# A change to a kernel

A Trainium2 kernel in raw Bass. Each change is traced through the code before it is run; then its result is given, and at the end why.

## The inputs

From the reference program:

~~~python
kernel_name = 'mk_adaln_d1_jaxref_r8_0dc757'
~~~

The reference program's inputs, by name, type and shape:

~~~text
L0_attn_x: float32 [8, 512, 256]
L0_attn_w_in: float32 [1280, 256]
L0_attn_w_out: float32 [256, 256]
L0_ffn_w_gate_up: float32 [2048, 256]
L0_ffn_w_proj: float32 [256, 1024]
L0_c: float32 [8, 256]
L0_wmod: float32 [256, 1536]
~~~

## The kernel

This version passes the check below. Parts that the changes do not touch are left out, as marked.

~~~python
import numpy as np
import concourse.bass as bass
from concourse import mybir
from contextlib import ExitStack
def adaln_attention_ffn_kernel(nc, x, w_in, w_out, w_gate_up, w_proj, c, wmod, gate_rows, out):
    fp32, fp16, bf16, i32 = mybir.dt.float32, mybir.dt.float16, mybir.dt.bfloat16, mybir.dt.int32
    ALU, ACT, AX = mybir.AluOpType, mybir.ActivationFunctionType, mybir.AxisListType
    P = 128
    B, S, D = x.shape
    HID = w_gate_up.shape[0] // 2
    NT = S // P
    NC = D // P
    NM = w_in.shape[0] // P
    NH = HID // P
    HEADS, CHUNK, GROUP = 16, 64, 64
# ... lines 16 to 30 left out
    with ctx:
        def sb(name, shape, dt=fp32):
            return ctx.enter_context(nc.sbuf_tensor(name, shape, dt))
        def sem(name):
            return ctx.enter_context(nc.semaphore(name))
        x_all = sb("x_all", [P, B, NT, D])
        ident = sb("ident", [P, P])
        ident16 = sb("ident16", [P, P], bf16)
# ... lines 39 to 42 left out
        win_hi = sb("win_hi", [P, NC, NM * P], fp16)
        win_lo = sb("win_lo", [P, NC, NM * P], fp16)
# ... lines 45 to 49 left out
        cols_p = sb("cols_p", [P, B, NM])
# ... lines 51 to 55 left out
        WU, WP = 2 * HID // P * D, D // P * HID
        WUNIT = 2 * S
# ... lines 58 to 64 left out
        row_peak = sb("row_peak", [P, NM])
        row_bits = sb("row_bits", [P, NM], i32)
        row_scale = sb("row_scale", [P, NM], i32)
        row_unscale = sb("row_unscale", [P, NM], i32)
        row_out = sb("row_out", [P, NM])
# ... lines 70 to 75 left out
        w_peak = sb("w_peak", [P, 1])
# ... lines 77 to 88 left out
        h2 = ffn_in[:, 1].rearrange("p (c s) -> p c s", s=S)
        h2_hi = ffn_in[:, 2, 0:S].bitcast(fp16).rearrange("p (c s) -> p c s", s=S)
        h2_lo = ffn_in[:, 2, S:2 * S].bitcast(fp16).rearrange("p (c s) -> p c s", s=S)
        now_h1 = sb("now_h1", [P, 2 * NC])
        now_p = sb("now_p", [P, NM])
# ... lines 94 to 106 left out
        QH = P // HD
# ... lines 108 to 126 left out
        def unit_raw(u, k):
            n = UNITS[u]
            at = n * WUNIT + k * S if n < 4 else WU + k * HID + (n - 4) * S
            return wraw[:, at:at + S].bitcast(bf16)
        def unit_space(at):
            return hidden_all[:, at // (6 * S), at % (6 * S):at % (6 * S) + S].bitcast(bf16)
        w_bf = [unit_space(at * S) for at in (0, 1, 2, 3, 8, 9)]
        wmag = [unit_raw(u, 0) for u in range(4)] + [unit_space(at * S) for at in (10, 11)]
        wscale = [unit_raw(u, 1) for u in range(6)]
        def unit_target(u, k):
# ... lines 137 to 139 left out
            first = 4 * (n - 4) + 2 * k
            return wprojT[:, first:first + 2, :].rearrange("p t d -> p (t d)")
        wmod_sb = ffn_in[:, :, :].rearrange("p a b -> p (a b)").rearrange("p (n m) -> p n m", m=6 * D)
        win = recur[:, :, :].rearrange("p a b -> p (a b)")[:, 0:NM * D].rearrange("p (m d) -> p m d", d=D)
# ... lines 144 to 147 left out
        ring = [ctx.enter_context(nc.psum_tensor(f"ring{n}", [P, S], fp32)) for n in range(4)]
        turn = [ctx.enter_context(nc.psum_tensor(f"turn{n}", [P, S], fp32)) for n in range(NC)]
        rows = [ctx.enter_context(nc.psum_tensor(f"rows{n}", [P, S], fp32)) for n in range(2)]
# ... lines 151 to 166 left out
        wraw_ps, wbf_ok, wmag_ok = sem("wraw_ps"), sem("wbf_ok"), sem("wmag_ok")
        wmean_ps, wscale_ok = sem("wmean_ps"), sem("wscale_ok")
        tern_ok, wsum_ps, wT_ok = sem("tern_ok"), sem("wsum_ps"), sem("wT_ok")
        scales_ps, nowf_first = sem("scales_ps"), sem("nowf_first")
        wpk_ok, wpk_ps = sem("wpk_ok"), sem("wpk_ps")
# ... lines 172 to 174 left out
        h1_act, h1_ok, h2_act, h2_ok = sem("h1_act"), sem("h1_ok"), sem("h2_act"), sem("h2_ok")
        proj_ps, proj_read = sem("proj_ps"), sem("proj_read")
# ... lines 177 to 179 left out
        qsum_ps, qms_ok, seed_ok, newton, qrs_ok, qrs_ps, q_scaled = (
            sem("qsum_ps"), sem("qms_ok"), sem("seed_ok"), sem("newton"), sem("qrs_ok"), sem("qrs_ps"), sem("q_scaled"))
        qwide_ok = sem("qwide_ok")
        y_ok, wo_ps, x1_ok, wga_ok = sem("y_ok"), sem("wo_ps"), sem("x1_ok"), sem("wga_ok")
        gate_ps, up_ps, silu_ok, hid_ok = sem("gate_ps"), sem("up_ps"), sem("silu_ok"), sem("hid_ok")
        hi_ok, lo_ok = sem("hi_ok"), sem("lo_ok")
        h2_last = sem("h2_last")
        gram_ps, hms_ok, hrs_ok = sem("gram_ps"), sem("hms_ok"), sem("hrs_ok")
        down_ps, f_scaled, out_ok, last_out = sem("down_ps"), sem("f_scaled"), sem("out_ok"), sem("last_out")
        WIN_ORDER = (A, K, V, G, Q)
        win_bank = ring[0:4] + rows[0:1]
        mod_bank = (rows[0], rows[1], rows[1])
        last_bank = rows[0:2] + ring[2:4]
        STEPS = 4
        LAST_TILES = ((0, 2), (2, 1), (3, 1))
        T2_AT = 6
        QSUM_AT = 0
        XN_AT, XN_TILES = 7, 2
        GATE_AT = (1, 2, 4)
        WIDEN_AT = 6
# ... lines 200 to 206 stand in the diff
            def load_wmod(n):
                sp.dma_start(wmod_sb[:, :, n * S:(n + 1) * S],
                             wmod[:, n * S:(n + 1) * S].rearrange("(n p) m -> p n m", p=P)).then_inc(wmod_in[n], 16)
            sp.dma_start(c_sb[:, :], c).then_inc(c_in, 16)
            sp.dma_start(win[:, :, :], w_in.rearrange("(n p) m -> p n m", p=P)).then_inc(win_in, 16)
            load_wmod(0)
            sp.dma_start(x_all[:, 0], x[0].rearrange("(n p) m -> p n m", p=P)).then_inc(x_in[0], 16)
            load_wmod(1)
            load_wmod(2)
            sp.dma_start(wraw[:, 0:WU].rearrange("p (n m) -> p n m", m=D),
                         w_gate_up.rearrange("(n p) m -> p n m", p=P)).then_inc(wu_in, 16)
            sp.dma_start(x_all[:, 1], x[1].rearrange("(n p) m -> p n m", p=P)).then_inc(x_in[1], 16)
            sp.dma_start(wraw[:, WU:].rearrange("p (n m) -> p n m", m=HID),
                         w_proj.rearrange("(n p) m -> p n m", p=P)).then_inc(wp_in, 16)
            sp.dma_start(wout[:, :, :], w_out.rearrange("(n p) m -> p n m", p=P)).then_inc(wout_in, 16)
            for b in range(2, B):
                sp.dma_start(x_all[:, b], x[b].rearrange("(n p) m -> p n m", p=P)).then_inc(x_in[b], 16)
            for n in range(2):
                sp.wait_ge(gc_ok, n + 1)
                sp.dma_start(gate_rows[n], gclamp[:, n]).then_inc(gates_stored, 16)
# ... lines 227 to 234 left out
            for n, (first, count) in enumerate(LAST_TILES):
                at = slice(first, first + count)
                sp.wait_ge(last_out, n + 1)
                sp.dma_start(x_rows[B - 1][:, at], x_all[:, B - 1, at]).then_inc(stored, 16)
# ... lines 239 to 252 left out
        def _(pool):
# ... lines 254 to 262 left out
            pool.affine_select(out=ident[:, :], in_=ones[:, :], compare_op=ALU.is_equal, fill=0.0, base=0,
# ... lines 264 to 271 left out
            for g in range(P // GROUP):
                at = slice(g * GROUP, (g + 1) * GROUP)
                pool.wait_ge(blocks_ok, g + 1)
                pool.memset(block_mean[at, at], 0.5 / GROUP).then_inc(blocks_ok, 1)
# ... lines 276 to 280 left out
            def query_norm(b):
# ... lines 282 to 284 left out
                for k in range(3):
                    at = n0 + 1 + k * STEPS
                    pool.wait_ge(newton, at)
                    pool.tensor_tensor(nt_a[:, :], q_rs[:, :], q_rs[:, :], ALU.mult).then_inc(newton, 1)
                    pool.wait_ge(newton, at + 1)
                    pool.tensor_tensor(nt_b[:, :], nt_a[:, :], q_nms[:, :], ALU.mult).then_inc(newton, 1)
                    pool.wait_ge(newton, at + 2)
                    pool.tensor_tensor(nt_a[:, :], nt_b[:, :], newton_add[:, :].to_broadcast([P, QN]), ALU.add).then_inc(newton, 1)
                    pool.wait_ge(newton, at + 3)
# ... lines 294 to 340 left out
        def _(act):
            act.wait_ge(c_in, 16)
            act.activation(c_act[:, :], c_sb[:, :], ACT.Silu).then_inc(c_silu, 1)
            act.wait_ge(row_scales, 1)
            for kind in WIN_ORDER:
                m = 2 * kind + 1
                act.activation(win[:, m, :], win[:, m, :], ACT.Copy,
                               scale=row_scale[:, m:m + 1].bitcast(fp32)).then_inc(win_scaled[1], 1)
            def mod_rows(n):
                act.wait_ge(mod_ps, n + 1)
                act.activation(mod[:, 2 * n:2 * n + 2, :].rearrange("b k d -> b (k d)"), mod_bank[n][0:B, :],
                               ACT.Copy).then_inc(mod_ok, 1)
            def win_high(j):
                kind = WIN_ORDER[j]
                act.wait_ge(win_ps, j + 1)
                act.activation(win_hi[:, :, 2 * kind * P:2 * (kind + 1) * P].rearrange("p c (m k) -> p m c k", k=P),
                               win_bank[j][:, :].rearrange("p (m c k) -> p m c k", c=NC, k=P),
                               ACT.Copy).then_inc(winhi_ok, 1)
            def round_unit(u, banks):
# ... lines 360 to 365 stand in the diff
                act.wait_ge(wmean_ps, u + 1)
                for k in range(2):
                    ins = act.activation(wscale[u][:, k * S:(k + 1) * S], banks[k][:, :], ACT.Copy)
                ins.then_inc(wscale_ok, 1)
            def store_unit(u):
                act.wait_ge(wsum_ps, u + 1)
                for k in range(2):
                    ins = act.activation(unit_target(u, k), TARGET_BANKS[u][k][:, :], ACT.Copy)
                ins.then_inc(wT_ok, 1)
            def modulate_half(h, hh, hh_hi, now, done):
                act.activation(hh[:, h], turn[h][:, :], ACT.Identity, bias=now[:, NC + h:NC + h + 1],
                               scale=now[:, h:h + 1]).then_inc(done, 1)
                act.activation(hh_hi[:, h], turn[h][:, :], ACT.Identity, bias=now[:, NC + h:NC + h + 1],
                               scale=now[:, h:h + 1]).then_inc(done, 1)
            def take(now, table, b, done):
                act.activation(now[:, :], row_of(table, b), ACT.Copy).then_inc(done, 1)
            def modulate1(b):
                if not isinstance(b, int) or b > 0:
                    take(now_h1, cols_h1, b, nowh_ok)
# ... lines 385 to 388 left out
            def evacuate(b, n):
                m = ORDER[n]
                kind, h = m // NC, m % NC
                act.wait_ge(proj_ps, b * NM + n + 1)
                src, scale = ring[n % 4][:, :], now_p[:, m:m + 1]
                if kind == A:
                    ins = act.activation(decay[:, h], src, ACT.Tanh, bias=one_col[:, 0:1], scale=scale)
                elif kind == K:
                    ins = act.activation(kv[:, h], src, ACT.Tanh, scale=scale)
                elif kind == V:
                    ins = act.activation(v_t[:, h], src, ACT.Copy, scale=scale)
                elif kind == G:
                    ins = act.activation(gate[:, h], src, ACT.Tanh, scale=scale)
                else:
                    act.activation(q_sq[:, h], src, ACT.Square, scale=scale)
                    ins = act.activation(q_t[:, h], src, ACT.Copy, scale=scale)
                ins.then_inc(proj_read, 1)
# ... lines 406 to 408 left out
            def projections(b, f):
                take_projection_scales(b)
                for n in range(NM):
                    evacuate(b, n)
                    if T2_AT - 1 <= n < T2_AT - 1 + NC:
                        if n == T2_AT - 1:
                            act.wait_ge(nowf_ok, f + 1)
                            act.wait_ge(t2_ps, f + 1)
                        modulate_half(n - T2_AT + 1, h2, h2_hi, now_f, h2_act)
            def query_ms(b):
                act.wait_ge(qsum_ps, b + 1)
                act.activation(q_nms[:, :], rows[0][:, 0:QN], ACT.Identity, bias=one_col[:, 2:3], scale=-0.5 / HD)
                act.activation(q_ms[:, :], rows[0][:, 0:QN], ACT.Identity, bias=one_col[:, 1:2],
                               scale=1.0 / HD).then_inc(qms_ok, 1)
            def query_widen(b):
                act.wait_ge(qrs_ok, b + 1)
                act.activation(q_rs_wide[:, :].rearrange("p (q e) -> p q e", e=HD),
                               q_rs[:, :].unsqueeze(2).to_broadcast([P, QN, HD]), ACT.Copy).then_inc(qwide_ok, 1)
            def silu(f, m):
                act.wait_ge(gate_ps, f * NH + m + 1)
                act.activation(silu_g[:, m % 2], ring[2 * ((m + 1) % 2)][:, :], ACT.Silu,
                               scale=now_f[:, 2 * NC:2 * NC + 1]).then_inc(silu_ok, 1)
            def high(f, m):
                act.wait_ge(hid_ok, f * NH + m + 1)
                act.activation(hid_hl[:, m, :, 0], hid[:, m].rearrange("p (t c) -> p t c", c=P),
                               ACT.Copy).then_inc(hi_ok, 1)
# ... lines 435 to 442 stand in the diff
                        high(f, m - 1)
                    if m == QSUM_AT and b is not None:
                        query_ms(b)
                    if m == WIDEN_AT and b is not None:
                        query_widen(b)
                high(f, NH - 1)
                if following is not None:
                    modulate1(following)
                if not isinstance(f, int) or f < B - 1:
                    act.wait_ge(hid_ok, (f + 1) * NH)
                    act.wait_ge(hms_ok, f + 1)
                    take(now_f, cols_f, f + 1, nowf_ok)
            mod_rows(0)
            for j in range(5):
                win_high(j)
            act.wait_ge(cols_ok, 1)
            modulate1(0)
            mod_rows(1)
            act.wait_ge(cols_ok, 2)
            take_projection_scales(0)
            for n in range(NM):
# ... lines 464 to 481 stand in the diff
                evacuate(1, n)
            scale_unit(3, rows)
# ... lines 484 to 507 stand in the diff
            ffn(0, 1, 2, first=True)
            with act.Fori(2, B - 1) as i:
                projections(i, i - 1)
                ffn(i - 1, i, i + 1)
            projections(B - 1, B - 2)
            ffn(B - 2, B - 1)
            act.wait_ge(nowf_ok, B)
            act.wait_ge(t2_ps, B)
            modulate_half(0, h2, h2_hi, now_f, h2_act)
            ffn(B - 1)
        @block.vector
        def _(dve):
            own = [0]
            def link(ins):
                own[0] += 1
                ins.then_inc(v_setup, 1)
                dve.wait_ge(v_setup, own[0])
            def exp_to_scale(dst, bits, k):
                link(nc.vector.tensor_scalar(dst, bits, -1.0, (k + 254) * EXP1, ALU.mult, ALU.add))
            def modulation_peaks(n):
                k_c, k_s = (CA, CB)[n], (SA, SB)[n]
                link(dve.tensor_scalar(mod[:, k_c], mod[:, k_c], 1.0, None, ALU.add))
                dve.tensor_reduce(peak[:, 2 * n:2 * n + 1], mod[:, k_c], AX.X, ALU.max, apply_absolute_value=True)
                link(dve.tensor_reduce(peak[:, 2 * n + 1:2 * n + 2], mod[:, k_s], AX.X, ALU.max,
                                       apply_absolute_value=True))
                dve.tensor_tensor(peak_diag[:, 2 * n:2 * n + 2], ident[0:B, 0:B].unsqueeze(1).to_broadcast([B, 2, B]),
                                  peak[:, 2 * n:2 * n + 2].unsqueeze(2).to_broadcast([B, 2, B]),
                                  ALU.mult).then_inc(peak_ok, 1)
            def modulation_powers(n):
                dve.wait_ge(peaks_ps, n + 1)
                link(dve.tensor_copy(modT[:, 4 * n:4 * n + 4, :].rearrange("p k b -> p (k b)"), rows[1][:, 0:4 * B]))
                link(dve.tensor_copy(peaks[:, 2 * n:2 * n + 2, :].rearrange("p k b -> p (k b)"),
                                     rows[1][:, 4 * B:6 * B]))
# ... lines 541 to 548 left out
            dve.tensor_copy(ident16[:, :], ident[:, :])
            for k in range(2):
                dve.tensor_scalar(pick[:, k], ident[:, :], (1.0 + k) / HID, None, ALU.mult)
            dve.wait_ge(cT_ps, 1)
            dve.tensor_copy(cT[:, :, :].rearrange("p n b -> p (n b)"), turn[0][:, 0:NC * B]).then_inc(cT_ok, 1)
            dve.wait_ge(win_in, 16)
            link(dve.tensor_reduce(row_peak[:, :], win[:, :, :], AX.X, ALU.max, apply_absolute_value=True))
# ... lines 556 to 566 left out
            def ln_combine(k, b, tiles=range(NT)):
# ... lines 568 to 574 left out
                at = slice(tiles[0], tiles[-1] + 1)
                dve.tensor_scalar(var_eps[:, k, at], meanvar[:, k, at, 1], LN_EPS, None,
# ... lines 577 to 588 left out
            def low_parts(n, hh, hh_hi, hh_lo, act_done, done, halves=range(NC)):
                for h in halves:
                    dve.wait_ge(act_done, (n * NC + h + 1) * 2)
                    dve.tensor_tensor(hh_lo[:, h], hh[:, h], hh_hi[:, h], ALU.subtract).then_inc(done, 1)
            def recurrence_prefix(b, halves=range(NC)):
                for h in halves:
                    dve.wait_ge(proj_read, b * NM + h + 1)
# ... lines 596 to 603 left out
            def key_value(b):
                for h in range(NC):
                    dve.wait_ge(proj_read, b * NM + 5 + h)
# ... lines 607 to 623 left out
            def gate_memory(b, h):
                if h == 0:
                    dve.wait_ge(proj_read, b * NM + 8)
# ... lines 627 to 635 left out
            def query_scale(b):
                dve.wait_ge(proj_read, b * NM + NM)
                for h in range(NC):
                    dve.wait_ge(qrs_ps, b * NC + h + 1)
                    dve.tensor_tensor(q_t[:, h], turn[h][:, :], q_t[:, h], ALU.mult).then_inc(q_scaled, 1)
# ... lines 641 to 653 left out
            def first_residual(b, halves=range(2)):
                for n in halves:
                    dve.wait_ge(wo_ps, b * 2 + n + 1)
                    xs = x_of(b)[:, 2 * n:2 * n + 2]
                    dve.tensor_tensor(xs, xs, ring[2 + n][:, :].rearrange("p (t d) -> p t d", d=D),
                                      ALU.add).then_inc(x1_ok, 1)
            def second_ln(b):
                dve.wait_ge(x1_ok, 2 * b + 2)
                dve.memset(tick[0:1, 0:1], 0.0)
                ln_statistics(1, b)
            def hidden(f, m):
                dve.wait_ge(silu_ok, f * NH + m + 1)
                dve.wait_ge(up_ps, f * NH + m + 1)
                dve.scalar_tensor_tensor(hid[:, m], ring[2 * ((m + 1) % 2) + 1][:, :],
# ... lines 668 to 673 left out
            def hidden_squares(f, tiles=range(NT)):
                for t in tiles:
                    if t % 2 == 0:
                        dve.wait_ge(gram_ps, f * 2 + t // 2 + 1)
                    gram = ring[t // 2][:, (t % 2) * 2 * P:(t % 2 + 1) * 2 * P]
# ... lines 679 to 689 left out
            def scale_ffn(f):
                dve.wait_ge(hrs_ok, f + 1)
                for t in range(NT):
                    if t % 2 == 0:
                        dve.wait_ge(down_ps, f * NT + t + 2)
                    scale_tile(f, t, rows[t // 2][:, (t % 2) * D:(t % 2 + 1) * D])
# ... lines 696 to 703 left out
            link(dve.tensor_scalar(row_out[:, A * NC:(G + 1) * NC], row_unscale[:, A * NC:(G + 1) * NC].bitcast(fp32),
                                   0.5, None, ALU.mult))
            normalise(0, 0, xn1)
            modulation_powers(0)
            for h in range(NC):
                dve.tensor_tensor(cols_h1[:, :, h], modT[:, 2 + h], s1, ALU.mult)
                link(dve.tensor_tensor(cols_h1[:, :, NC + h], modT[:, h], s1, ALU.mult))
            dve.tensor_copy(now_h1[:, :], cols_h1[:, 0]).then_inc(cols_ok, 1)
            dve.tensor_tensor(cols_p[:, :, :], row_out[:, :].unsqueeze(1).to_broadcast([P, B, NM]),
                              u1.unsqueeze(2).to_broadcast([P, B, NM]), ALU.mult).then_inc(cols_ok, 1)
            def win_low(j):
                kind = WIN_ORDER[j]
                at = slice(2 * kind * P, 2 * (kind + 1) * P)
                dve.wait_ge(winhi_ok, j + 1)
                dve.tensor_tensor(win_lo[:, :, at].rearrange("p c (m k) -> p m c k", k=P),
                                  win_bank[j][:, :].rearrange("p (m c k) -> p m c k", c=NC, k=P),
                                  win_hi[:, :, at].rearrange("p c (m k) -> p m c k", k=P),
                                  ALU.subtract).then_inc(winlo_ok, 1)
            for j in range(3):
                win_low(j)
# ... lines 724 to 734 stand in the diff
                dve.tensor_tensor(mag, mag, w, ALU.subtract).then_inc(tern_ok, 1)
            def ffn_tiles(f, b=None, following=None, first=False):
                for m in range(NH):
                    hidden(f, m)
                    if m == 0 and b is not None:
                        query_seed(b)
                        gate_memory(b, 0)
                    if m in GATE_AT and b is not None:
                        n = 1 + GATE_AT.index(m)
                        if n == 2:
                            gate_memory(b, 1)
                        else:
                            gate_value(n // 2)
                    if m == GW_AT and b is not None:
                        gate_weights(b)
# ... lines 750 to 755 stand in the diff
                    if following is not None and m == XN_AT:
                        normalise(0, following, xn1, range(XN_TILES))
                low(f, NH - 1)
                if following is not None:
                    normalise(0, following, xn1, range(XN_TILES, NT))
            def step(b, f, last=False):
                if not last:
                    first_ln(b + 1)
                first_residual(f)
                second_ln(f)
                normalise(1, f, xn2)
                recurrence_prefix(b)
                low_parts(f, h2, h2_hi, h2_lo, h2_act, h2_ok)
                recurrence(b)
                ffn_tiles(f, b, None if last else b + 1)
                query_scale(b)
                combine(b)
                if not last:
                    hidden_squares(f)
                    low_parts(b + 1, h1, h1_hi, h1_lo, h1_act, h1_ok)
                    scale_ffn(f)
            def scale_peak():
                dve.wait_ge(wpk_ps, 1)
                dve.tensor_reduce(w_peak1[:, :], ring[1][0:1, 128:256], AX.X, ALU.max).then_inc(wpk_ok, 1)
            def hidden_powers():
                dve.wait_ge(wpk_ps, 2)
                dve.tensor_copy(w_peak_all[:, :], ring[1][:, 256:257]).then_inc(wpk_ok, 1)
                dve.wait_ge(wpk_ok, 3)
                link(dve.tensor_tensor(bound[:, 2], peaks[:, 2], peaks[:, 3], ALU.add))
                link(dve.tensor_scalar(bound[:, 2], bound[:, 2], w_peak_all[:, 0:1], N_LN * N_LN * TERN_MAX, ALU.mult, ALU.mult))
                link(dve.tensor_scalar(bound[:, 2], bound[:, 2], 2.0 ** -14, None, ALU.max))
                link(dve.tensor_scalar(bound_bits[:, 2], bound[:, 2].bitcast(i32), EXP_MASK, None, ALU.bitwise_and))
                exp_to_scale(pow2[:, 2], bound_bits[:, 2], 6)
                sG = pow2[:, 2].bitcast(fp32)
                link(dve.tensor_tensor(hid_scale[:, :], sG, sG, ALU.mult))
                link(dve.tensor_tensor(hid_scale2[:, :], hid_scale[:, :], hid_scale[:, :], ALU.mult))
                dve.tensor_copy(cols_f[:, :, 2 * NC], u2)
                dve.tensor_tensor(cols_f[:, :, 2 * NC + 1], u2, hid_scale[:, :], ALU.mult)
# ... lines 794 to 800 stand in the diff
            recurrence(0)
# ... lines 802 to 813 stand in the diff
                dve.tensor_tensor(cols_f[:, :, h], modT[:, 6 + h], s2, ALU.mult)
                dve.tensor_tensor(cols_f[:, :, NC + h], modT[:, 4 + h], s2, ALU.mult).then_inc(cols_ok, 1)
            query_scale(0)
            dve.wait_ge(gates_in[0], 16)
# ... lines 818 to 835 stand in the diff
                dve.wait_ge(x_in[b], 16)
            ffn_tiles(0, 1, 2, first=True)
            query_scale(1)
            combine(1)
            hidden_squares(0)
            low_parts(2, h1, h1_hi, h1_lo, h1_act, h1_ok)
            dve.wait_ge(gates_in[1], 16)
            scale_ffn(0)
            with dve.Fori(2, B - 1) as i:
                step(i, i - 1)
            step(B - 1, B - 2, last=True)
            f = B - 1
            for n in range(2):
                tiles = range(2 * n, 2 * n + 2)
                first_residual(f, (n,))
                dve.wait_ge(x1_ok, 2 * f + n + 1)
                for t in tiles:
                    ln_tile(1, f, t)
                ln_combine(1, f, tiles)
# ... lines 855 to 860 left out
            for dst in (h2, h2_hi):
                dve.tensor_scalar(dst[:, 1], turn[1][:, :], now_f[:, 1:2], now_f[:, NC + 1:NC + 2],
                                  ALU.mult, ALU.add).then_inc(h2_last, 1)
            low_parts(f, h2, h2_hi, h2_lo, h2_act, h2_ok, range(1))
            dve.wait_ge(h2_last, 2)
            dve.tensor_tensor(h2_lo[:, 1], h2[:, 1], h2_hi[:, 1], ALU.subtract).then_inc(h2_ok, 1)
# ... lines 867 to 870 left out
            for first, count in LAST_TILES:
                for t in range(first, first + count):
                    dve.wait_ge(down_ps, f * NT + t + 1)
                    scale_tile(f, t, last_bank[t][:, 0:D])
                dve.wait_ge(f_scaled, f * NT + first + count)
                xs = x_all[:, f, first:first + count]
                dve.tensor_tensor(xs, xs, ffn_g[:, first:first + count], ALU.add).then_inc(last_out, 1)
        @block.tensor
        def _(pe):
            pe.wait_ge(ident_ok, 1)
            pe.wait_ge(c_silu, 1)
            for h in range(NC):
                mm = pe.transpose(turn[0][:, h * B:(h + 1) * B], c_act[:, h * P:(h + 1) * P], ident[0:B, 0:B])
            mm.then_inc(cT_ps, 1)
            pe.wait_ge(cT_ok, 1)
            def modulation(n):
                pe.wait_ge(wmod_in[n], 16)
                for h in range(NC):
                    mm = pe.matmul(mod_bank[n][0:B, :], cT[:, h, :], wmod_sb[:, h, n * S:(n + 1) * S],
                                   start=(h == 0), stop=(h == NC - 1))
                mm.then_inc(mod_ps, 1)
            def turn_win(j):
                for which in range(2):
                    pe.wait_ge(win_scaled[which], j + 1)
                for k in range(4):
                    m, h = 2 * WIN_ORDER[j] + k // 2, k % 2
                    mm = pe.transpose(win_bank[j][:, k * P:(k + 1) * P], win[:, m, h * P:(h + 1) * P], ident[:, :])
                mm.then_inc(win_ps, 1)
            def turn_modulation(n):
                pe.wait_ge(peak_ok, n + 1)
                for i, k in enumerate(((SA, CA), (SB, CB))[n]):
                    for h in range(NC):
                        at = (2 * i + h) * B
                        pe.transpose(rows[1][:, at:at + B], mod[:, k, h * P:(h + 1) * P], ident[0:B, 0:B])
                pe.matmul(rows[1][:, 4 * B:6 * B], ones[0:B, :],
                          peak_diag[:, 2 * n:2 * n + 2, :].rearrange("b k c -> b (k c)"),
                          start=True, stop=True).then_inc(peaks_ps, 1)
            def turn_tokens(src, done, tiles=range(NT)):
                for h in range(NC):
                    for t in tiles:
                        mm = pe.transpose(turn[h][:, t * P:(t + 1) * P], src[:, t, h * P:(h + 1) * P], ident[:, :])
                if tiles[-1] == NT - 1:
                    mm.then_inc(done, 1)
# ... lines 914 to 919 left out
            def project_tile(b, n):
                m, k = ORDER[n], 0
                for h in range(NC):
                    if n == 0:
                        pe.wait_ge(h1_ok, b * NC + h + 1)
                    w_hi, w_lo = win_hi[:, h, m * P:(m + 1) * P], win_lo[:, h, m * P:(m + 1) * P]
                    for w, r in ((w_hi, h1_hi), (w_hi, h1_lo), (w_lo, h1_hi)):
                        mm = pe.matmul(ring[n % 4][:, :], w, r[:, h, :], start=(k == 0), stop=(k == 5))
                        k += 1
                mm.then_inc(proj_ps, 1)
            def project(b, f):
                pe.wait_ge(hms_ok, b - 1)
                for n in range(NM):
                    if n == T2_AT:
                        ln_turn2(f)
                    if n >= 4:
                        pe.wait_ge(proj_read, b * NM + n - 3)
                    elif n >= 2:
                        pe.wait_ge(x1_ok, f * 2 + n - 1)
                    project_tile(b, n)
            def query_sums(b):
                pe.wait_ge(proj_read, b * NM + NM)
                for j in range(NT):
                    for h in range(NC):
                        at = (j * NC + h) * QH
                        mm = pe.matmul(rows[0][:, at:at + QH], q_sq[:, h, j * P:(j + 1) * P], head_sum[:, :],
                                       start=True, stop=True)
                mm.then_inc(qsum_ps, 1)
            def query_spread(b):
                pe.wait_ge(qwide_ok, b + 1)
                for h in range(NC):
                    for j in range(NT):
                        at = (j * NC + h) * P
                        mm = pe.transpose(turn[h][:, j * P:(j + 1) * P], q_rs_wide[:, at:at + P], ident[:, :])
                    mm.then_inc(qrs_ps, 1)
            def output_projection(b):
                for t in range(NT):
                    for h in range(NC):
                        if t == 0:
                            pe.wait_ge(y_ok, b * NC + h + 1)
                            if h == 0:
                                pe.wait_ge(wga_ok, b + 1)
                        mm = pe.matmul(ring[2 + t // 2][:, (t % 2) * D:(t % 2 + 1) * D], q_t[:, h, t * P:(t + 1) * P],
                                       wout_ga[:, h, :], start=(h == 0), stop=(h == NC - 1))
                    if t % 2:
                        mm.then_inc(wo_ps, 1)
            def gate_up(f, m, b=None):
                if m < 2 and b is not None:
                    pe.wait_ge(proj_read, b * NM + 8 + 2 * m)
# ... lines 969 to 971 left out
                for which, done in ((0, gate_ps), (1, up_ps)):
                    k, at = 0, (which * NH + m) * P
                    for h in range(NC):
                        if m == 0 and which == 0:
                            pe.wait_ge(h2_ok, f * NC + h + 1)
                        for r in (h2_hi, h2_lo):
                            mm = pe.matmul(ring[2 * ((m + 1) % 2) + which][:, :], wguT[:, h, at:at + P], r[:, h, :],
                                           start=(k == 0), stop=(k == 3))
                            k += 1
                    mm.then_inc(done, 1)
            def square_sums(n):
                for t in (2 * n, 2 * n + 1):
                    for m in range(NH):
                        mm = pe.matmul(ring[n][:, (t % 2) * 2 * P:(t % 2 + 1) * 2 * P], hid_hl[:, m, t, 0],
                                       hid_hl[:, m, t].rearrange("p k c -> p (k c)"),
                                       start=(m == 0), stop=(m == NH - 1))
                mm.then_inc(gram_ps, 1)
            def down_part(f, t, m, dst):
                for part in range(2):
                    mm = pe.matmul(dst, hid_hl[:, m, t, part], wprojT[:, m, :],
                                   start=(m == 0 and part == 0), stop=(m == NH - 1 and part == 1))
                if m == NH - 1:
                    mm.then_inc(down_ps, 1)
            def down(f, tiles, parts=range(NH)):
                for t in tiles:
                    for m in parts:
# ... lines 998 to 1000 left out
                        down_part(f, t, m, rows[t // 2][:, (t % 2) * D:(t % 2 + 1) * D])
            def turn_unit(u, banks):
                n = UNITS[u]
                pe.wait_ge(wu_in if n < 4 else wp_in, 16)
                for k in range(2):
                    for j in range(4):
                        if n < 4:
                            at = n * WUNIT + j * D + k * P
                        else:
                            at = WU + (j % 2) * HID + (4 * (n - 4) + 2 * k + j // 2) * P
                        mm = pe.transpose(banks[k][:, j * P:(j + 1) * P], wraw[:, at:at + P], ident[:, :])
                mm.then_inc(wraw_ps, 1)
            def mean_unit(u, banks):
                pe.wait_ge(wmag_ok, u + 1)
                for k in range(2):
                    mm = pe.matmul(banks[k][:, :], block_mean[:, :], wmag[u][:, k * S:(k + 1) * S], start=True, stop=True)
                mm.then_inc(wmean_ps, 1)
            def sum_unit(u):
                pe.wait_ge(tern_ok, u + 1)
                for k in range(2):
                    bank, at = TARGET_BANKS[u][k], slice(k * S, (k + 1) * S)
                    pe.matmul(bank[:, :], ident16[:, :], w_bf[u][:, at], start=True, stop=False)
                    mm = pe.matmul(bank[:, :], ident16[:, :], wmag[u][:, at], start=False, stop=True)
                mm.then_inc(wsum_ps, 1)
            def gather_scales():
                pe.wait_ge(tern_ok, 4)
# ... lines 1027 to 1033 stand in the diff
                query_spread(b)
                down(f, (0, 1))
                pe.wait_ge(q_scaled, b * NC + NC)
                ln_turn1(b + 1)
                square_sums(0)
                square_sums(1)
                down(f, (2, 3))
            modulation(0)
            for j in range(2):
                turn_win(j)
            turn_modulation(0)
            for j in range(2, 4):
                turn_win(j)
            pe.wait_ge(mod_ok, 1)
            turn_win(4)
            ln_turn1(0)
            pe.wait_ge(cols_ok, 1)
            modulation(1)
            pe.wait_ge(sel_ok, 2)
            pe.wait_ge(blocks_ok, 3)
            pe.wait_ge(mod_ok, 2)
            for n in range(NM):
                if n < 4 or n == 8:
                    pe.wait_ge(winlo_ok, 5 if n == 8 else n + 1)
                if n >= 4:
                    pe.wait_ge(proj_read, n - 3)
                project_tile(0, n)
                if n == 2:
                    pe.wait_ge(winlo_ok, 5)
                    turn_unit(0, rows)
                elif n == 5:
                    pe.wait_ge(wbf_ok, 2)
                    turn_unit(1, rows)
            pe.wait_ge(proj_read, 8)
            mean_unit(0, ring[2:4])
            mean_unit(1, turn)
            pe.wait_ge(wbf_ok, 4)
            query_sums(0)
            pe.wait_ge(wscale_ok, 2)
            ln_turn1(1)
            turn_unit(2, ring[0:2])
            modulation(2)
            pe.wait_ge(wout_in, 16)
            for h in range(NC):
                for m in range(NC):
                    mm = pe.transpose(ring[2][:, h * D + m * P:h * D + (m + 1) * P], wout[:, m, h * P:(h + 1) * P],
                                      ident[:, :])
            mm.then_inc(wout_ps, 1)
            pe.wait_ge(qms_ok, 1)
            pe.wait_ge(mod_ok, 3)
            mean_unit(2, rows)
            pe.wait_ge(h1_act, 2 * NC * 2)
            turn_unit(3, turn)
            pe.wait_ge(wbf_ok, 6)
            for n in range(2):
                project_tile(1, n)
            pe.wait_ge(wscale_ok, 3)
            turn_modulation(1)
            pe.wait_ge(woutT_ok, 1)
            project_tile(1, 2)
            pe.wait_ge(wbf_ok, 8)
            query_spread(0)
            project_tile(1, 3)
            pe.wait_ge(cols_ok, 2 + NC)
            mean_unit(3, rows)
# ... lines 1099 to 1138 stand in the diff
                    else:
                        pe.wait_ge(wT_ok, 5)
                    sum_unit(4 + SUM_AT.index(m))
            pe.wait_ge(wT_ok, 6)
            ffn_out(0, 1)
            output_projection(1)
            def attend_and_expand(b):
                project(b, b - 1)
                for m in range(NH):
                    gate_up(b - 1, m, b)
                    if m == QSUM_AT:
                        query_sums(b)
            with pe.Fori(2, B - 1) as i:
                attend_and_expand(i)
                ffn_out(i - 1, i)
                output_projection(i)
            attend_and_expand(B - 1)
            query_spread(B - 1)
            down(B - 2, (0, 1))
            output_projection(B - 1)
# ... lines 1159 to 1202 left out
~~~

## The check

Each version is built for the chip and then run in the instruction-level simulator with its race detector on. The run must end, and the outputs must be finite and agree with the reference within bounds. A version can fail by a data race, a semaphore race, a deadlock, NaN or inf, wrong values, a read of memory that it has not written, or a refusal by the build. The simulator fills memory that was never written with NaN and refuses most reads of bytes that still belong to an earlier tile.

## Change 1, to the kernel above

~~~diff
--- before.py
+++ after.py
@@ -200,7 +200,7 @@
         GW_AT = 6
         LN_AT = 2
         TERN_AT, SUM_AT = (1, 3), (3, 5)
-        TARGET_BANKS = (rows, rows, turn, turn, rows, rows)
+        TARGET_BANKS = (rows, turn, rows, turn, rows, rows)
         block = ctx.enter_context(nc.Block())
         @block.sync
         def _(sp):
@@ -360,6 +360,7 @@
                 act.wait_ge(wraw_ps, u + 1)
                 for k in range(2):
                     act.activation(w_bf[u][:, k * S:(k + 1) * S], banks[k][:, :], ACT.Copy).then_inc(wbf_ok, 1)
+            def magnitude(u):
                 act.wait_ge(wbf_ok, 2 * u + 2)
                 act.activation(wmag[u], w_bf[u], ACT.Abs, scale=2.0).then_inc(wmag_ok, 1)
             def scale_unit(u, banks):
@@ -435,8 +436,8 @@
             def ffn(f, b=None, following=None, first=False):
                 for m in range(NH):
                     silu(f, m)
-                    if first and m == 0:
-                        scale_unit(5, turn)
+                    if first and m < 2:
+                        scale_unit(4 + m, turn)
                     if first and m in SUM_AT:
                         store_unit(4 + SUM_AT.index(m))
                     if m >= 1:
@@ -464,18 +465,22 @@
                 evacuate(0, n)
                 if n == 3:
                     round_unit(0, rows)
+                    magnitude(0)
                 elif n == 6:
                     round_unit(1, rows)
+                    magnitude(1)
             scale_unit(0, ring[2:4])
             scale_unit(1, turn)
             query_ms(0)
             modulate1(1)
             mod_rows(2)
             round_unit(2, ring[0:2])
+            magnitude(2)
             scale_unit(2, rows)
             act.wait_ge(wout_ps, 1)
             act.activation(woutT[:, :, :].rearrange("p c m -> p (c m)"), ring[2][:, :], ACT.Copy, scale=0.5).then_inc(woutT_ok, 1)
             round_unit(3, turn)
+            magnitude(3)
             take_projection_scales(1)
             query_widen(0)
             for n in range(4):
@@ -484,24 +489,24 @@
             for n in range(4, 6):
                 evacuate(1, n)
             store_unit(0)
-            for n in range(6, 8):
+            store_unit(1)
+            for n in range(6, 9):
                 evacuate(1, n)
-            store_unit(1)
             store_unit(2)
-            for n in range(8, NM):
-                evacuate(1, n)
+            evacuate(1, 9)
+            store_unit(3)
             act.wait_ge(gc_ok, 2)
             act.wait_ge(peaks_ps, 2)
             round_unit(4, rows)
-            store_unit(3)
             act.wait_ge(cols_ok, 2 + NC)
             act.activation(now_f[:, 0:2 * NC], cols_f[:, 0, 0:2 * NC], ACT.Copy).then_inc(nowf_first, 1)
             act.wait_ge(nowf_first, 1)
             act.wait_ge(t2_ps, 1)
             for h in range(NC):
                 modulate_half(h, h2, h2_hi, now_f, h2_act)
-            scale_unit(4, rows)
-            round_unit(5, rows)
+            round_unit(5, ring[2:4])
+            magnitude(4)
+            magnitude(5)
             act.wait_ge(cols_ok, 2 + NC + 1)
             act.activation(now_f[:, 2 * NC:], cols_f[:, 0, 2 * NC:], ACT.Copy).then_inc(nowf_ok, 1)
             act.wait_ge(nowf_ok, 1)
@@ -724,11 +729,13 @@
             low_parts(0, h1, h1_hi, h1_lo, h1_act, h1_ok)
             for j in range(3, 5):
                 win_low(j)
-            def ternary(u):
-                w, mag, scl = w_bf[u], wmag[u], wscale[u]
+            def compare(u):
+                mag, scl = wmag[u], wscale[u]
                 dve.wait_ge(wscale_ok, u + 1)
                 link(dve.tensor_scalar(scl, scl, SCALE_MIN, None, ALU.max))
                 link(dve.tensor_tensor(mag, mag, scl, ALU.is_gt))
+            def ternary(u):
+                w, mag, scl = w_bf[u], wmag[u], wscale[u]
                 link(dve.tensor_tensor(mag, mag, scl, ALU.mult))
                 link(dve.scalar_tensor_tensor(mag.bitcast(i32), w.bitcast(i32), SIGNS, mag.bitcast(i32),
                                               ALU.bitwise_and, ALU.bitwise_or))
@@ -750,6 +757,7 @@
                     if first and m == LN_AT:
                         first_ln(following)
                     if first and m in TERN_AT:
+                        compare(4 + TERN_AT.index(m))
                         ternary(4 + TERN_AT.index(m))
                     if m >= 1:
                         low(f, m - 1)
@@ -794,7 +802,7 @@
                 dve.tensor_scalar(cols_f[:, :, 2 * NC + 2], hid_scale2[:, :], RMS_EPS, None, ALU.mult).then_inc(cols_ok, 1)
             def peak_of_scales():
                 dve.wait_ge(scales_ps, 1)
-                dve.tensor_reduce(w_peak[:, :], ring[0][:, 0:64], AX.X, ALU.max).then_inc(wpk_ok, 1)
+                dve.tensor_reduce(w_peak[:, :], ring[1][:, 0:64], AX.X, ALU.max).then_inc(wpk_ok, 1)
             recurrence_prefix(0)
             dve.wait_ge(x_in[1], 16)
             first_ln(1)
@@ -802,12 +810,15 @@
             for h in range(NC):
                 gate_half(0, h)
             normalise(0, 1, xn1)
+            compare(0)
             query_seed(0)
             ternary(0)
+            compare(1)
             ternary(1)
             low_parts(1, h1, h1_hi, h1_lo, h1_act, h1_ok)
             dve.wait_ge(mod_ok, 3)
             modulation_peaks(1)
+            compare(2)
             ternary(2)
             modulation_powers(1)
             for h in range(NC):
@@ -818,18 +829,18 @@
             dve.wait_ge(woutT_ok, 1)
             gate_weights(0)
             combine(0)
+            compare(3)
             ternary(3)
             first_residual(0)
             second_ln(0)
+            peak_of_scales()
             recurrence_prefix(1, range(1))
             normalise(1, 0, xn2)
-            peak_of_scales()
             recurrence_prefix(1, range(1, NC))
             scale_peak()
-            low_parts(0, h2, h2_hi, h2_lo, h2_act, h2_ok, range(1))
             key_value(1)
-            low_parts(0, h2, h2_hi, h2_lo, h2_act, h2_ok, range(1, NC))
             hidden_powers()
+            low_parts(0, h2, h2_hi, h2_lo, h2_act, h2_ok)
             for h in range(NC):
                 memory_scan(1, h)
             for b in range(2, B):
@@ -1027,7 +1038,7 @@
                 for u in range(4):
                     for j in range(8):
                         at = (u * 8 + j) * 2
-                        mm = pe.matmul(ring[0][:, at:at + 2], wscale[u][:, j * P:(j + 1) * P], ident16[:, 0:P:GROUP],
+                        mm = pe.matmul(ring[1][:, at:at + 2], wscale[u][:, j * P:(j + 1) * P], ident16[:, 0:P:GROUP],
                                        start=True, stop=True)
                 mm.then_inc(scales_ps, 1)
             def ffn_out(f, b):
@@ -1099,40 +1110,44 @@
             for n in range(4, 6):
                 pe.wait_ge(proj_read, NM + n - 3)
                 project_tile(1, n)
+            output_projection(0)
             pe.wait_ge(wscale_ok, 4)
             sum_unit(0)
+            sum_unit(1)
             for n in range(6, 8):
                 pe.wait_ge(proj_read, NM + n - 3)
+                pe.wait_ge(x1_ok, n - 5)
                 project_tile(1, n)
+            pe.wait_ge(proj_read, NM + 6)
+            gather_scales()
+            project_tile(1, 8)
             pe.wait_ge(wT_ok, 1)
-            sum_unit(1)
+            sum_unit(2)
+            pe.wait_ge(wpk_ok, 1)
+            project_tile(1, 9)
+            pe.wait_ge(wT_ok, 2)
+            sum_unit(3)
+            pe.wait_ge(wT_ok, 3)
+            turn_unit(4, rows)
             pe.wait_ge(proj_read, NM + 8)
-            output_projection(0)
-            sum_unit(2)
-            for n in range(8, NM):
-                project_tile(1, n)
-            pe.wait_ge(wT_ok, 2)
-            turn_unit(4, rows)
-            pe.wait_ge(wT_ok, 3)
-            sum_unit(3)
+            turn_unit(5, ring[2:4])
             pe.wait_ge(proj_read, NM + NM)
-            gather_scales()
+            pe.transpose(ring[1][0:1, 128:256], w_peak[:, :], ident[:, :]).then_inc(wpk_ps, 1)
             pe.wait_ge(wT_ok, 4)
             ln_turn2(0)
-            pe.wait_ge(wpk_ok, 1)
-            pe.transpose(ring[1][0:1, 128:256], w_peak[:, :], ident[:, :]).then_inc(wpk_ps, 1)
-            mean_unit(4, rows)
-            pe.wait_ge(wscale_ok, 5)
-            turn_unit(5, rows)
             pe.wait_ge(wpk_ok, 2)
             pe.matmul(ring[1][:, 256:257], ones[0:1, :], w_peak1[:, :], start=True, stop=True).then_inc(wpk_ps, 1)
+            pe.wait_ge(wbf_ok, 12)
             for m in range(NH):
                 if m == 1:
                     pe.wait_ge(wpk_ok, 3)
                 gate_up(0, m, 1)
                 if m == 0:
+                    mean_unit(4, turn)
+                    query_sums(1)
+                elif m == 1:
+                    pe.wait_ge(wscale_ok, 5)
                     mean_unit(5, turn)
-                    query_sums(1)
                 elif m in SUM_AT:
                     if m == SUM_AT[0]:
                         pe.wait_ge(qms_ok, 2)
~~~

### Trace

1. Hunks in order.
   - TARGET_BANKS: unit 1 moves from `rows` to `turn`, unit 2 from `turn` to `rows`.
   - ACT: `magnitude(u)` is split from `round_unit` (wbf_ok, wmag_ok).
   - ACT `ffn`: scale_unit(4) at m=0 and scale_unit(5) at m=1, both from `turn`.
   - ACT main: the stores, evacuate(1, 6..9) and round_unit(5, ring[2:4]) are reordered.
   - DVE: `compare` is split from `ternary`. peak_of_scales reads ring[1] and moves earlier. low_parts(0, h2) moves after hidden_powers.
   - PE: gather_scales writes ring[1]. output_projection(0) moves ahead of `pe.wait_ge(wscale_ok, 4)`. The sum_unit, turn_unit and mean_unit calls are reordered, with new waits on x1_ok, NM+6 and wbf_ok 12.

2. TARGET_BANKS. sum_unit(0) writes rows after wscale_ok 4, which follows ACT's reads in `scale_unit(3, rows)`. sum_unit(1) writes turn. The last reader of turn is query_scale(0) on DVE, and combine(0) follows it on the y_ok path that output_projection(0) awaits. sum_unit(2) needs rows back: `pe.wait_ge(wT_ok, 1)` covers store_unit(0). sum_unit(3) needs turn: wT_ok 2 covers store_unit(1). turn_unit(4, rows) waits wT_ok 3. ln_turn2(0) waits wT_ok 4. All of these close.

3. `magnitude`. `act.wait_ge(wbf_ok, 2 * u + 2)` travels with the Abs. For units 4 and 5 the waits are 10 and 12. Both roundings are issued earlier on ACT, so both counts arrive. mean_unit still waits wmag_ok u+1. Closed.

4. `compare`/`ternary`. Each `link` waits on its own v_setup count, so mag is complete before the later multiply. With query_seed(0) between compare(0) and ternary(0), nothing printed writes mag[0]. Closed.

5. output_projection(0), the moved block. It writes `ring[2 + t // 2]`, so t=0,1 go to ring[2] and t=2,3 to ring[3]. What did those banks hold? `project_tile` writes `ring[n % 4]`: project_tile(1, 2) filled ring[2] and project_tile(1, 3) filled ring[3]. Their readers are ACT's evacuate(1, 2) and evacuate(1, 3), which raise proj_read to NM+3 and NM+4, that is 13 and 14 with NM=10.

6. PE waits between those tiles and the new write. After project_tile(1, 2): wbf_ok 8, then query_spread(0) waits qwide_ok 1. After project_tile(1, 3): cols_ok 4, then wmag_ok 4 inside mean_unit(3). The loop waits `proj_read, NM + n - 3`: 11 for n=4 and 12 for n=5. Then output_projection(0) waits y_ok 1, wga_ok 1 and y_ok 2. None of the proj_read values reaches 13 or 14.

7. Could one of the other semaphores imply evacuate(1, 2)? ACT's order is round_unit(3), magnitude(3), take_projection_scales(1), query_widen(0), evacuate(1, 0..3), `scale_unit(3, rows)`. So wbf_ok 8, wmag_ok 4 and qwide_ok 1 all come before evacuate(1, 0). The first ACT signal after evacuate(1, 3) is wscale_ok 4, and PE waits for it only after output_projection(0).

8. Could y_ok or wga_ok imply it through DVE? Before combine(0), DVE waits in the printed code on mod_ok 3, wscale_ok up to 3 (compare(2)), peaks_ps 2, qrs_ps 1 and 2, gates_in[0] and woutT_ok 1. ACT raises its part of these before evacuate(1, 0). qrs_ps comes from PE before project_tile(1, 3). compare(3), which needs wscale_ok 4, follows combine(0). recurrence_prefix(1), the first printed DVE wait on a batch-1 proj_read, is later still. The body of combine and part of Pool are left out. The data they handle there is batch 0, and gates come from the modulation rows, so no printed line links them to evacuate(1, 2) or (1, 3).

9. The result is that PE's write of ring[2] is unordered with ACT's Tanh read of ring[2], and the same holds for ring[3]. The old code put `pe.wait_ge(proj_read, NM + 8)` in front of output_projection(0). The Trainium skill's PSUM page says two engines on one bank and quadrant need a semaphore guard, and that hardware does not arbitrate. Being likely later in time because the y_ok path is long does not create an order.

10. Remaining PE order. Tiles 6 and 7 overwrite ring[2] and ring[3] after `pe.wait_ge(x1_ok, n - 5)`, values 1 and 2, raised by first_residual(0), the reader of those banks. Closed. Tile 8 into ring[0] needs NM+5, covered by NM+6. gather_scales into ring[1] needs tile 5 evacuated, exactly NM+6. Tile 9 into ring[1] waits wpk_ok 1, set by peak_of_scales after its read. The w_peak transpose waits NM+NM, so tile 9 has been read. Closed.

11. WAR on q_t: evacuate(1, 8) writes it after proj_ps NM+9, and PE read it in output_projection(0), earlier on PE. Closed by PE's in-order matmuls.

12. Deadlock. x1_ok 1 needs ternary(3), hence wscale_ok 4, hence mean_unit(3), which PE issued earlier. ACT does store 0, store 1, evacuate 6 to 8, store 2, evacuate 9, store 3. PE supplies sum 0, sum 1, tiles 6 to 8, sum 2, tile 9, sum 3 in the same order. hidden_powers waits wpk_ps 2. PE raises that after ln_turn2(0) and wpk_ok 2, neither of which needs h2_ok. PE's wbf_ok 12 needs t2_ps 1, already issued. No cycle appears.

13. ring[2:4] for turn_unit(5) waits proj_read NM+8. gate_up m=0 overwrites it after wbf_ok 12. mean_unit(4, turn) follows wbf_ok 12, which sits after modulate_half on ACT. mean_unit(5, turn) waits wscale_ok 5. Closed.

14. Weighing: deadlock, values and never-written reads show nothing. The one fault is the missing order between evacuate(1, 2), evacuate(1, 3) and output_projection(0) on ring[2] and ring[3], present on every schedule as an unordered pair. Only an unseen wait in the omitted lines, such as those of the batch-0 combine or Pool, could close it. The forecast is a data race reported in PSUM.

Verdict before the run: it fails with a data race (chance of passing: 14 in 100).

### Result

The version failed with a data race.

~~~text
PsumBankConflict: PSUM bank conflict (core 0): PE WRITE(ring2) and the earlier Activation READ(ring2) both use PSUM bank 2, partitions 0-31, and nothing orders them: the earlier instruction is Activation instruction #62 and engine PE is only synchronized with Activation instructions through #61.
Prior Instruction I-440 : ACT Activation wait:S[proj_ps]>=13 out=[dt.float32@kv_set:[[1024, 128], [1, 512]]] in=[dt.float32@ring2_set:[[512, 128], [1, 512]], 0, dt.float32@now_p_set+2:[[10, 128], [1, 1]], 0] func=ActivationFunctionType.Tanh  update:S[proj_read]++1
Current Instruction I-2079 :  PE Matmult wait:S[wga_ok]>=1 out=[dt.float32@ring2_set:[[512, 128], [1, 256]]] in=[dt.float32@wout_ga_set:[[512, 128], [1, 256]], dt.float32@query_set:[[2048, 128], [1, 128]]] start_tensor_calc=True stop_tensor_calc=False tile_size=(128, 128) tile_position=(0, 0) 
~~~

## Trying a fix

Step 9 found it: Activation #62, waiting `proj_ps` >= 13, is `evacuate(1, 2)`; PE's `proj_read` wait of 12 covers Activation only through #61. I-2079 is `output_projection(0)` writing `ring2`. A wait for 14 orders both evacuations, of `ring[2]` and `ring[3]`.

~~~diff
--- before.py
+++ after.py
@@ -1111,4 +1111,5 @@
                 pe.wait_ge(proj_read, NM + n - 3)
                 project_tile(1, n)
+            pe.wait_ge(proj_read, NM + 4)
             output_projection(0)
             pe.wait_ge(wscale_ok, 4)
~~~

Count 14 is raised by `evacuate(1, 3)`, after `evacuate(1, 2)` on the same engine, so both reads precede the writes. ACT reaches that count before `scale_unit(3, rows)`, and PE has already issued tiles 2 and 3, so no cycle arises. Only ACT raises `proj_read` in the printed code. The remaining risk is a second fault hidden by the first, in the reordered units or in memory shared through left-out lines. Chance of passing: 84 in 100.

The patched version passed the check.

The run confirms that a wait for 14 before the block orders both evacuations before the writes in the simulator; the patched version was not run on a chip. This cures the fault and keeps the move. It orders slightly more than each bank needs: the `ring[2]` half also waits for `evacuate(1, 3)`. A wait for `NM + 3` before t=0 and one for `NM + 4` before t=2 would order each bank separately.

## Why change 1 failed

Two engines that use one PSUM bank and quadrant have to be ordered, as the message and the Trainium skill's PSUM page both say. The old `pe.wait_ge(proj_read, NM + 8)` gave that order for both banks. By that page a chip does not arbitrate: an overlap raises an error and corrupts reads, and an early write replaces unread data. Whether the `y_ok` path hides this in time on a chip was not run.

The trace in hindsight. Steps 5 to 7 decided it, and they hold. The message confirms the `ring[2]` pair; it does not name `ring[3]`, for which the same count argument stands.

Step 8 rested on left-out lines of `combine` and of Pool; the message settles that they give no order to the Activation read it names. The step's list of DVE waits is not full (batch-0 `proj_read` and `h1_act` are absent), but the ACT signals behind those also precede `evacuate(1, 0)`. Step 9 called the reads of tiles 2 and 3 Tanh reads, which rests on `ORDER`, a left-out line; the message bears this out for tile 2.

The pass of the patched version shows that the places closed in steps 2, 3, 4, 10, 11, 12 and 13 raise no fault in the simulator.

To carry over. When a PE block that writes PSUM is moved ahead of a wait, take each bank it writes and find the last access to that bank by each other engine. Then check that a wait PE has already passed comes after that access: a high enough count of the semaphore the access raises, or another semaphore raised only after the access is complete.
